# A change to a kernel

A Trainium2 kernel in Tile. Each change is traced through the code before it is run; then its result is given, and at the end why.

## The inputs

The reference program's inputs, by name, type and shape:

~~~text
x: float32 [16, 256, 256]
ctx_1024: float32 [16, 256, 256]
mask_BxS2_bk1: bool [16, 256]
L0_attn_A: float32 [64, 64]
L0_attn_Bm: float32 [256, 64]
L0_attn_W_imp: float32 [256, 64]
L0_attn_W_router: float32 [64, 256]
L0_attn_compress: float32 [64, 256, 128]
L0_attn_K: float32 [8192, 128]
L0_attn_V: float32 [8192, 256]
L0_xattn_Wq: float32 [256, 1024]
L0_xattn_Wkv: float32 [256, 2048]
L0_xattn_Wo: float32 [1024, 256]
L0_xattn_bo: float32 [256]
L0_ffn_controller: float32 [256, 32, 4]
L0_ffn_f1: float32 [256, 32, 4, 32]
L0_ffn_bias: float32 [32, 4, 32]
L0_ffn_f2: float32 [32, 4, 32, 256]
~~~

## The kernel

This version passes the check below.

~~~python
from contextlib import ExitStack
from functools import partial
import concourse.bass as bass
import concourse.tile as tile
from concourse import mybir
from concourse._compat import with_exitstack
F32 = mybir.dt.float32
FR = mybir.dt.float32r
BF = mybir.dt.bfloat16
U32 = mybir.dt.uint32
U8 = mybir.dt.uint8
AF = mybir.ActivationFunctionType
ALU = mybir.AluOpType
AX = mybir.AxisListType
PSUM = bass.MemoryType.PSUM
DRAM = bass.MemoryType.DRAM
B, S, D, T = 16, 256, 256, 4096
NT = T // 128
R, NC, NK, SD = 128, 64, 8192, 64
H, DH = 16, 64
NQ = 0
E5 = 148.4131591025766
EM5 = 0.006737946999085467
@with_exitstack
def decoder(ctx, tc, x, xT, cT, mT, A, AT, Bm, WiT, WrT, comp, KT, V, Wq, Wkv, Wo, bo,
            ctl, f1, fb, f2, ident, tie, bd4, out):
    nc = tc.nc
    vec, act, pool, pe, sp = nc.vector, nc.scalar, nc.gpsimd, nc.tensor, nc.sync
    def mm3(ps, lh, ll, rh, rl, start, stop):
        pe.matmul(ps, lh, rh, start=start, stop=False)
        pe.matmul(ps, lh, rl, start=False, stop=False)
        return pe.matmul(ps, ll, rh, start=False, stop=stop)
    cst = ctx.enter_context(tc.tile_pool(name="cst", bufs=1))
    dr = ctx.enter_context(tc.tile_pool(name="dr", bufs=1, space=DRAM))
    idt = cst.tile([128, 128], F32, name="idt")
    sp.dma_start(idt, ident)
    mhalf = cst.tile([128, 1], F32, name="mhalf")
    pool.memset(mhalf, -0.5)
    scd = dr.tile([128, 4096], F32, name="scd")
    wks = dr.tile([128, 2, 2, 2048], F32, name="wks")
    x1d = [dr.tile([256, D], F32, name=f"x1d{b}") for b in range(B)]
    x1td = [dr.tile([128, 2, S], F32, name=f"x1td{b}") for b in range(B)]
    khd = [dr.tile([2, 64, H, S], F32, name=f"khd{p}") for p in range(B // 2)]
    vsd = [dr.tile([512, 1024], F32, name=f"vsd{p}") for p in range(B // 2)]
    x2d = [dr.tile([256, D], F32, name=f"x2d{b}") for b in range(B)]
    pmd = [dr.tile([128, 256], F32, name=f"pmd{b}") for b in range(B)]
    qd = [dr.tile([4, 128, 512], F32, name=f"qd{b}") for b in range(NQ)]
    zd = [dr.tile([8, 256], F32, name=f"zd{m}") for m in range(2 * B)]
    def ln_stats(y, sm):
        st = sm.tile([128, 6], F32, name="ln_st", tag="ln_st")
        vec.bn_stats(st, y)
        mv = sm.tile([128, 2], F32, name="ln_mv", tag="ln_mv")
        vec.bn_aggr(mv, st)
        rs = sm.tile([128, 1], F32, name="ln_rs", tag="ln_rs")
        pool.tensor_scalar(rs, mv[:, 1:2], 1e-5, None, ALU.add)
        pool.tensor_tensor(rs, rs, mhalf, ALU.pow)
        return mv, rs
    def ln_apply(dst, y, st):
        vec.tensor_scalar(dst, y, st[0][:, 0:1], st[1], ALU.subtract, ALU.mult)
    def layernorm(dst, y, sm):
        ln_apply(dst, y, ln_stats(y, sm))
    def split(hdst, ldst, f):
        act.copy(hdst, f)
        pool.tensor_tensor(ldst, f, hdst, ALU.subtract)
    sc = cst.tile([128, 2, 128], F32, name="sc")
    xb = cst.tile([128, 2, 256], F32, name="xb")
    def load_xb(b):
        sp.dma_start(xb, xT[:, b * 256:(b + 1) * 256].rearrange("(c p) s -> p c s", p=128))
    def load_sc(b, src):
        v = src.rearrange("(q c b) (k r) -> c b q k r", c=2, b=B, r=128)
        return [sp.dma_start(sc[:, dc, :], v[dc, b]) for dc in range(2)][1]
    def routing(KTh, KTl):
        with ExitStack() as es:
            ent = lambda **k: es.enter_context(tc.tile_pool(**k))
            p1 = ent(name="p1", bufs=1)
            cp = ent(name="cmp", bufs=5)
            kp = ent(name="kst", bufs=2)
            ps_c = ent(name="ps_c", bufs=2, space=PSUM)
            ps_r = ent(name="ps_r", bufs=2, space=PSUM)
            ps_a = ent(name="ps_a", bufs=1, space=PSUM)
            ps_s = ent(name="ps_s", bufs=2, space=PSUM)
            bank = lambda p, tag: p.tile([128, 512], F32, name=tag, tag=tag)
            Tk = p1.tile([128, 2, 2, 64], F32, name="sq")
            for a in range(2):
                sp.dma_start(Tk[0:64, 0, a], A)
                sp.dma_start(Tk[0:64, 1, a], AT)
            for a in range(2):
                sp.dma_start(Tk[64:128, 0, a], A)
            bm = p1.tile([128, 2, 64], F32, name="bm")
            sp.dma_start(bm, Bm.rearrange("(c p) n -> p c n", p=128))
            wr = p1.tile([128, 2, 64], F32, name="wr")
            sp.dma_start(wr, WrT.rearrange("(c p) n -> p c n", p=128))
            xf = p1.tile([128, 8, 2, 512], F32, name="xf")
            xl = xf.rearrange("p g c t -> p (g c t)")
            for g in range(8):
                sp.dma_start(xf[:, g], xT[:, g * 512:(g + 1) * 512].rearrange("(c p) t -> p c t", p=128))
            wit = p1.tile([64, 256], F32, name="wit")
            sp.dma_start(wit, WiT)
            hpm = p1.tile([128, 2, 16, 32], F32, name="hpm")
            pool.memset(hpm, 0.0)
            w2 = p1.tile([128, 32], F32, name="w2")
            pool.memset(w2, 0.0)
            def load_comp(c, cf=None):
                if cf is None:
                    cf = cp.tile([128, 2048], F32, name="cf")
                sp.dma_start(cf, comp[:, c * 2048:(c + 1) * 2048])
                cfs.append(cf)
            cfs = []
            for c in range(5):
                load_comp(c)
            sq = [Tk]
            for k in range(7):
                t0 = sq[-1]
                ps = bank(ps_c, "chain")
                pe.matmul(ps[:, 0:128], t0[0:64, 1], t0[0:64, 0].rearrange("p a e -> p (a e)"), start=True, stop=True)
                pe.matmul(ps[:, 128:256], t0[0:64, 0], t0[0:64, 1].rearrange("p a e -> p (a e)"), start=True, stop=True)
                t1 = p1.tile([128, 2, 2, 64], F32, name=f"sq{k}")
                vec.tensor_copy(t1, ps[:, 0:256].rearrange("p (x a e) -> p x a e", x=2, a=2))
                sq.append(t1)
            sk = []
            for k in range(4):
                p, pp = sq[2 * k], sq[2 * k + 1]
                t = p1.tile([128, 2, 64], F32, name=f"sk{k}")
                ps = bank(ps_a, "hps")
                pe.matmul(ps[0:64, 0:64], pp[0:64, 1, 0], p[0:64, 0, 0], start=True, stop=True)
                act.copy(t[0:64, 0], ps[0:64, 0:64])
                act.copy(t[64:128, 0], pp[64:128, 0, 0])
                act.copy(t[0:64, 1], p[0:64, 0, 0])
                act.copy(t[64:128, 1], idt[64:128, 64:128])
                sk.append(t)
            u = p1.tile([128, 2048], F32, name="u0")
            for g in range(8):
                ps = bank(ps_s, "scp")
                for dc in range(2):
                    for a in range(2):
                        pe.matmul(ps[a * 64:(a + 1) * 64, 0:256], bm[:, dc, :], xf[:, g, dc, a::2],
                                  start=(dc == 0), stop=(dc == 1))
                (vec.tensor_copy if g % 2 else act.copy)(u[:, g * 256:(g + 1) * 256], ps[:, 0:256])
            hT = p1.tile([64, 16], F32, name="hT")
            last = {}
            u0 = u
            for k in range(4):
                n = 2048 >> (2 * k + 2)
                ps = bank(ps_a, "vps")
                v = u.rearrange("p (n f) -> p n f", f=4) if k < 3 else u.rearrange("p (n f) -> p n f", f=2)
                nh = 2 if k == 0 else 1
                for hf in range(nh):
                    m = slice(hf * n // nh, (hf + 1) * n // nh)
                    for l in range(2):
                        for a in range(2 if k < 3 else 1):
                            mm = pe.matmul(ps[a * 64:(a + 1) * 64, m] if k < 3 else ps[0:64, 0:16], sk[k][:, l, :],
                                      v[:, m, 2 * a + l] if k < 3 else v[:, :, l], start=(l == 0), stop=(l == 1))
                    last[k] = mm
                    if k < 3:
                        if hf == 0:
                            u = p1.tile([128, n], F32, name=f"u{k + 1}")
                            u1 = u if k == 0 else u1
                        vec.tensor_copy(u[:, m], ps[:, m])
                    else:
                        vec.tensor_copy(hT, ps[0:64, 0:16])
            er = p1.tile([128, NT, 64], F32, name="er")
            mx = p1.tile([128, NT], F32, name="mx")
            def prefer(g, after):
                rt = bank(ps_r, "rt")
                with tc.issue_after(after.ins):
                    for dc in range(2):
                        for a in range(2):
                            pe.matmul(rt[a * 64:(a + 1) * 64, :], wr[:, dc, :], xf[:, g * 2 + a, dc, :],
                                      start=(dc == 0), stop=(dc == 1))
                rs = p1.tile([128, 512], F32, name="rs", bufs=2)
                act.copy(rs, rt)
                rp = bank(ps_c, "chain")
                with tc.issue_after(after.ins):
                    for k in range(4):
                        pe.transpose(rp[:, k * 128:(k + 1) * 128], rs[:, k * 128:(k + 1) * 128], idt)
                rv = rp.rearrange("p (k a n) -> p a k n", a=2, n=64)
                m_ = mx[:, g * 8:g * 8 + 8].rearrange("p (a k) -> p a k", a=2)
                e_ = er[:, g * 8:g * 8 + 8, :].rearrange("p (a k) n -> p a k n", a=2)
                vec.tensor_reduce(m_, rv, AX.X, ALU.max)
                vec.tensor_tensor(e_, rv, m_.unsqueeze(3).broadcast_to([128, 2, 4, 64]), ALU.subtract)
                ex = act.activation(e_, e_, AF.Exp)
                vec.tensor_reduce(m_, e_, AX.X, ALU.add)
                return ex
            prefer(0, last[1])
            prefer(1, last[3])
            hpp = bank(ps_a, "hps")[:, 0:32].rearrange("p (c b) -> p c b", b=16)
            for dc in range(2):
                pe.matmul(hpp[:, dc, :], wit[:, dc * 128:(dc + 1) * 128], hT, start=True, stop=True)
            vec.tensor_copy(hpm.rearrange("p c (j i) q -> p c j (i q)", j=4)[:, :, :, 0:100:33],
                            hpp.rearrange("p c (j i) -> p c j i", i=4))
            ips = bank(ps_a, "vps")
            for i in range(4):
                for dc in range(2):
                    for j in range(4):
                        b = j * 4 + i
                        mm = pe.matmul(ips[j * 32:(j + 1) * 32, 0:256], hpm[:, dc, b, :], xf[:, b // 2, dc, (b % 2) * 256:(b % 2) * 256 + 256],
                                  start=(i == 0 and dc == 0), stop=(i == 3 and dc == 1), tile_position=(0, j * 32))
            nm = p1.tile([128, 1], F32, name="nm")
            vec.tensor_reduce(nm, ips[:, 0:256], AX.X, ALU.max)
            vec.tensor_scalar(nm, nm, -1.0, None, ALU.mult)
            il = u1[:, 0:256]
            ss = p1.tile([128, 1], F32, name="ss")
            act.activation(il, ips[:, 0:256], AF.Exp, bias=nm, accum_out=ss)
            load_comp(5, u0)
            prefer(2, mm)
            ex = prefer(3, mm)
            load_xb(0)
            load_comp(6, xl[:, 4096:6144])
            load_comp(7, xl[:, 6144:8192])
            for c in range(8):
                kf = kp.tile([128, 1024], F32, name="kf", bufs=3)
                sl = slice(c * 1024, c * 1024 + 1024)
                sp.dma_start(kf, KT[:, sl])
                with tc.issue_after(ex.ins):
                    act.copy(KTh[:, sl], kf)
                pool.tensor_tensor(KTl[:, sl], kf, KTh[:, sl], ALU.subtract)
            vec.reciprocal(mx, mx)
            tps = bank(ps_a, "hps")
            for hf in range(2):
                pe.transpose(tps[:, hf * 128:(hf + 1) * 128], il[:, hf * 128:(hf + 1) * 128], idt)
            vec.tensor_tensor(hpm.rearrange("p h (j i) q -> p h j (i q)", j=4)[:, :, :, 0:100:33],
                              tps[:, 0:256].rearrange("p (h j i) -> p h j i", h=2, j=4)[:, :, :, 0:4],
                              mx.rearrange("p (j i h) -> p h j i", h=2, i=4), ALU.mult)
            nps = bank(ps_a, "vps")
            for i in range(4):
                for hf in range(2):
                    for j in range(4):
                        b = j * 4 + i
                        pe.matmul(nps[j * 32:(j + 1) * 32, 0:64], hpm[:, hf, b, :], er[:, b * 2 + hf, :],
                                  start=(i == 0 and hf == 0), stop=(i == 3 and hf == 1), tile_position=(0, j * 32))
            nw = p1.tile([128, 2, 64], F32, name="nw")
            rn = p1.tile([128, 1], F32, name="rn")
            vec.tensor_reduce(rn, nps[:, 0:64], AX.X, ALU.add)
            vec.scalar_tensor_tensor(rn, ss, 1e-8, rn, ALU.mult, ALU.add)
            vec.reciprocal(rn, rn)
            vec.tensor_scalar(nw, nps[:, 0:64].unsqueeze(1).broadcast_to([128, 2, 64]), rn, None, ALU.mult)
            wps = bank(ps_a, "hps")
            pe.transpose(wps[:, 0:128], nw.rearrange("p a n -> p (a n)"), idt)
            for g in range(2):
                r = slice(g * 64, g * 64 + 64)
                vec.tensor_copy(w2[r, g * 16:g * 16 + 16].rearrange("n (j i) -> n j i", i=4),
                                wps[r, 0:128].rearrange("n (j q) -> n j q", j=4)[:, :, 0:4])
            for c in range(8):
                so = xl[:, c * 512:(c + 1) * 512]
                ps = bank(ps_s, "scp")
                for q in range(4):
                    pe.matmul(ps[q * 32:(q + 1) * 32, :], w2, cfs[c][:, q * 512:(q + 1) * 512], start=True, stop=True,
                              tile_position=(0, q * 32))
                if c % 2:
                    act.copy(so, ps)
                else:
                    vec.tensor_copy(so, ps)
                if c in (3, 7):
                    if c == 7:
                        load_sc(0, xl[:, 0:4096])
                    sl = slice(c * 512 - 1536, c * 512 + 512)
                    sp.dma_start(scd[:, sl], xl[:, sl])
    def layer_a(wqh, wql):
        with ExitStack() as es:
            ent = lambda **k: es.enter_context(tc.tile_pool(**k))
            kp = ent(name="a_k", bufs=1, side="right")
            KTh = kp.tile([128, NK], FR, name="KTh")
            KTl = kp.tile([128, NK], FR, name="KTl")
            routing(KTh, KTl)
            ssp = [ent(name=f"a_s{k}", bufs=1) for k in range(2)]
            wp = ent(name="a_w", bufs=2)
            gp = ent(name="a_g", bufs=12)
            tp = ent(name="a_t", bufs=1)
            sm = ent(name="a_sm", bufs=6)
            psS = ent(name="psS", bufs=2, space=PSUM)
            psP = ent(name="psP", bufs=2, space=PSUM)
            psQ = ent(name="psQ", bufs=1, space=PSUM)
            psT = ent(name="psT", bufs=1, space=PSUM)
            def evac(ps):
                f = tp.tile([128, 512], F32, name="sf", bufs=4)
                act.copy(f, ps)
                return f
            cts = [None]
            vw_ = {}
            def wkv_unit(c):
                f = tp.tile([128, 512], F32, name="sf", bufs=4)
                t = tp.tile([128, 2, 512], FR, name="st", bufs=1)
                dc, o = c // 4, (c % 4) * 512
                with tc.issue_after(scl[1].ins):
                    sp.dma_start(f, Wkv[dc * 128:(dc + 1) * 128, o:o + 512])
                with tc.issue_after(ev[0].ins):
                    split(t[:, 0, :], t[:, 1, :], f)
                sp.dma_start(wks[:, :, dc, o:o + 512], t.bitcast(F32))
            def wq_unit(c):
                f = tp.tile([128, 512], F32, name="sf", bufs=4)
                dc, o = c // 2, (c % 2) * 512
                sp.dma_start(f, Wq[dc * 128:(dc + 1) * 128, o:o + 512])
                split(wqh[:, dc, o:o + 512], wql[:, dc, o:o + 512], f)
            def load_pair(p):
                cth = tp.tile([128, 2, 512], FR, name="cth")
                ctl_ = tp.tile([128, 2, 512], FR, name="ctl")
                for dc in range(2):
                    f = tp.tile([128, 512], F32, name="sf", bufs=4)
                    sp.dma_start(f, cT[dc * 128:(dc + 1) * 128, p * 512:(p + 1) * 512])
                    split(cth[:, dc, :], ctl_[:, dc, :], f)
                cts[0] = cth, ctl_
            def k_unit(p, c):
                cth, ctl_ = cts[0]
                w = wp.tile([128, 2, 2, 128], FR, name="kw")
                sp.dma_start(w.bitcast(F32), wks[:, :, :, c * 128:(c + 1) * 128])
                ps = psP.tile([128, 512], F32, name="pj")
                for dc in range(2):
                    mm3(ps, w[:, 0, dc, :], w[:, 1, dc, :], cth[:, dc, :], ctl_[:, dc, :], dc == 0, dc == 1)
                f = evac(ps).rearrange("q (b s) -> q b s", b=2)
                for hp in range(2):
                    sp.dma_start(khd[p][:, :, 2 * c + hp, :].rearrange("b d s -> d b s"), f[hp * 64:(hp + 1) * 64])
            def v_unit(p, c, tt):
                cth, ctl_ = cts[0]
                if tt == 0:
                    vw_[c] = wp.tile([128, 2, 2, 256], FR, name="vw")
                    sp.dma_start(vw_[c].bitcast(F32), wks[:, :, :, 1024 + c * 256:1280 + c * 256])
                w = vw_[c]
                ps = psP.tile([128, 512], F32, name="pj")
                for k in range(2):
                    tk = slice(tt * 256 + k * 128, tt * 256 + k * 128 + 128)
                    for dc in range(2):
                        mm3(ps[:, k * 256:(k + 1) * 256], cth[:, dc, tk], ctl_[:, dc, tk],
                            w[:, 0, dc, :], w[:, 1, dc, :], dc == 0, dc == 1)
                f = evac(ps)
                sp.dma_start(vsd[p][tt * 256:(tt + 1) * 256, c * 256:(c + 1) * 256].rearrange("(k q) n -> q k n", q=128),
                             f.rearrange("q (k n) -> q k n", k=2))
            def make_q(b):
                if b:
                    load_xb(b)
                    scl[b] = load_sc(b, scd)
                ps = psQ.tile([128, 512], F32, name="pq")
                for dc in range(2):
                    pe.matmul(ps[:, 0:256], sc[:, dc, :], xb[:, dc, :], start=(dc == 0), stop=(dc == 1))
                qh = tp.tile([128, 256], FR, name="qh", bufs=2)
                ql = tp.tile([128, 256], FR, name="ql", bufs=2)
                qf = tp.tile([128, 256], F32, name="qf")
                act.copy(qf, ps[:, 0:256])
                split(qh, ql, qf)
                qs[b] = qh, ql
            sqr = 1.0 / (float(R) ** 0.5)
            qs, s_, g_, y_, scl, ev, sl_, x1T = {}, {}, {}, {}, {}, {}, {}, {}
            def score_chunk(n, c):
                qh, ql = qs[n // 2]
                tk = slice((n % 2) * 128, (n % 2) * 128 + 128)
                if c == 0:
                    s_[n] = ssp[n % 2].tile([128, NK], F32, name="s")
                ps = psS.tile([128, 1024], F32, name="ss")
                for k in range(2):
                    o = slice(c * 1024 + k * 512, c * 1024 + k * 512 + 512)
                    sl_[n, c] = mm3(ps[:, k * 512:(k + 1) * 512], qh[:, tk], ql[:, tk], KTh[:, o], KTl[:, o], True, True)
                ev[n] = act.copy(s_[n][:, c * 1024:(c + 1) * 1024], ps)
            def topk_max(n):
                s = s_[n]
                m8 = sm.tile([128, 8], F32, name="m8")
                vec.max(m8, s)
                w = sm.tile([128, 8], F32, name="w")
                nm = sm.tile([128, 1], F32, name="nm")
                act.mul(nm, m8[:, 0:1], -sqr)
                sw = sm.tile([128, 1], F32, name="sw")
                act.activation(w, m8, AF.Exp, bias=nm, scale=sqr, accum_out=sw)
                g_[n] = m8, w, sw
            def topk_index(n):
                m8, w, sw = g_[n]
                i8 = sm.tile([128, 8], U32, name="i8")
                vec.max_index(i8, m8, s_.pop(n))
                vec.reciprocal(sw, sw)
                act.activation(w, w, AF.Copy, scale=sw)
                gs = []
                for k in range(8):
                    g = gp.tile([128, D], F32, name="g")
                    pool.indirect_dma_start(out=g, out_offset=None, in_=V,
                                            in_offset=bass.IndirectOffsetOnAxis(ap=i8[:, k:k + 1], axis=0))
                    gs.append(g)
                g_[n] = gs, w
            def load_x(n):
                y_[n] = tp.tile([128, D], F32, name="y", bufs=3)
                sp.dma_start(y_[n], x[n * 128:n * 128 + 128, :])
            def combine(n):
                gs, w = g_.pop(n)
                y = y_[n]
                if n == N - 1:
                    for k in range(8):
                        vec.scalar_tensor_tensor(y, gs[k], w[:, k:k + 1], y, ALU.mult, ALU.add)
                else:
                    for k in range(8):
                        act.activation(gs[k], gs[k], AF.Copy, scale=w[:, k:k + 1])
                        if k:
                            pool.tensor_tensor(gs[0], gs[0], gs[k], ALU.add)
                    pool.tensor_tensor(y, y, gs[0], ALU.add)
                sq = gs[1]
                st = sm.tile([128, 4], F32, name="lst")
                act.activation(sq, y, AF.Copy, scale=-1.0 / D, accum_out=st[:, 0:1])
                act.activation(sq, y, AF.Square, bias=st[:, 0:1], accum_out=st[:, 1:2])
                pool.tensor_scalar(st[:, 1:2], st[:, 1:2], 1.0 / D, 1e-5, ALU.mult, ALU.add)
                pool.tensor_tensor(st[:, 1:2], st[:, 1:2], mhalf, ALU.pow)
                act.activation(st[:, 2:3], st[:, 0:1], AF.Copy, scale=st[:, 1:2])
                y_[n] = y, st
            def finish(n):
                b, tt = n // 2, n % 2
                tk = slice(tt * 128, tt * 128 + 128)
                y, st = y_.pop(n)
                act.activation(y, y, AF.Identity, scale=st[:, 1:2], bias=st[:, 2:3])
                sp.dma_start(x1d[b][tk, :], y)
                ps = psT.tile([128, 512], F32, name="pt")
                for dc in range(2):
                    pe.transpose(ps[:, dc * 128:(dc + 1) * 128], y[:, dc * 128:(dc + 1) * 128], idt)
                f = tp.tile([128, 2, 128], F32, name="x1f", bufs=1)
                act.copy(f, ps[:, 0:256].rearrange("p (c t) -> p c t", c=2))
                sp.dma_start(x1td[b][:, :, tk], f)
            def q_unit(b, g):
                if g == 0:
                    f = tp.tile([128, 512], F32, name="sf", bufs=4)
                    sp.dma_start(f, x1td[b].rearrange("p c t -> p (c t)"))
                    x1T[b] = [tp.tile([128, 2, 256], FR, name=f"x1T{l}", bufs=1) for l in range(2)]
                    split(*x1T[b], f.rearrange("p (c t) -> p c t", c=2))
                xh, xl = x1T[b]
                ps = psP.tile([128, 512], F32, name="pj")
                for c in range(2):
                    w = slice((2 * g + c) * 128, (2 * g + c) * 128 + 128)
                    for dc in range(2):
                        mm3(ps[:, c * 256:(c + 1) * 256], wqh[:, dc, w], wql[:, dc, w], xh[:, dc, :], xl[:, dc, :], dc == 0, dc == 1)
                sp.dma_start(qd[b][g], evac(ps))
            make_q(0)
            for c in range(8):
                score_chunk(0, c)
            make_q(1)
            N = 2 * B
            nq = [0]
            qpos = lambda n: () if n < 5 or n >= N or nq[0] >= 4 * NQ else (4,) if n >= 40 else (4,)
            for n in range(N + 2):
                fill = []
                if n < N:
                    topk_max(n)
                    if n == 0:
                        for c in range(8):
                            wkv_unit(c)
                    if 1 <= n < 5:
                        wq_unit(n - 1)
                    if n % 4 == 0:
                        load_pair(n // 4)
                    p, r = n // 4, n % 4
                    units = [partial(k_unit, p, c) for c in range(8)]
                    for c in range(4):
                        units[4 * c + 2:4 * c + 2] = [partial(v_unit, p, c, 0), partial(v_unit, p, c, 1)]
                    o = (0, 3, 7, 11, 16)
                    fill = units[o[r]:o[r + 1]]
                for c in range(8):
                    if n + 1 < N:
                        score_chunk(n + 1, c)
                    if fill and c in (1,2,3,5,7):
                        g = sl_.get((n + 1 - 0, c))
                        with tc.issue_after(g.ins) if g else ExitStack():
                            fill.pop(0)()
                    if c in qpos(n):
                        with tc.issue_after(sl_[n + 1, c].ins) if n + 1 < N else ExitStack():
                            q_unit(*divmod(nq[0], 4))
                        nq[0] += 1
                    if c == 5:
                        if 0 <= n - 2 < N:
                            finish(n - 2)
                        if 0 <= n - 1 < N:
                            load_x(n - 1)
                        if n < N:
                            topk_index(n)
                while fill:
                    fill.pop(0)()
                if 0 <= n - 1 < N:
                    combine(n - 1)
                if n % 2 == 1 and (n + 1) // 2 + 1 < B:
                    make_q((n + 1) // 2 + 1)
    def layer_b(wqh, wql):
        with ExitStack() as es:
            ent = lambda **k: es.enter_context(tc.tile_pool(**k))
            lp = ent(name="b_l", bufs=3, side="right")
            ep = ent(name="b_e", bufs=4, side="right")
            e1 = ent(name="b_e1", bufs=2)
            cb = ent(name="b_c", bufs=1)
            ez = ent(name="b_ez", bufs=7)
            up = ent(name="b_u", bufs=3)
            cw = ent(name="b_cw", bufs=1)
            op = ent(name="b_o", bufs=2)
            sm = ent(name="b_sm", bufs=2)
            psE = ent(name="psE", bufs=4, space=PSUM)
            psA = ent(name="psA", bufs=2, space=PSUM)
            psQ = ent(name="psQ", bufs=1, space=PSUM)
            psO = ent(name="psO", bufs=1, space=PSUM)
            mu = cb.tile([128, 2, 16], U8, name="mu")
            sp.dma_start(mu, mT.rearrange("(c p) b -> p c b", p=128))
            ub = cb.tile([128, 2, 16], F32, name="ub")
            vec.tensor_copy(ub, mu)
            vec.tensor_scalar(ub, ub, E5 - EM5, EM5, ALU.mult, ALU.add)
            vts = []
            for k in range(2):
                vts.append(cb.tile([128, 2, 512], F32, name=f"v{k}"))
            on = cb.tile([128, 2, 32], F32, name="on")
            pool.memset(on, 0.0)
            for r in range(2):
                pool.memset(on[:, r, r * 16:r * 16 + 16], 1.0)
            qk, uz_, o_, x1_, z_, x1T, es_ = {}, {}, {}, {}, {}, {}, {}
            def load_batch(b):
                xh = e1.tile([128, 2, 256], FR, name="x1Th")
                xl = e1.tile([128, 2, 256], FR, name="x1Tl")
                xf = e1.tile([128, 2, 256], F32, name="x1Tf", bufs=1)
                sp.dma_start(xf, x1td[b])
                split(xh, xl, xf)
                x1T[b] = xh, xl
            def load_x1(b):
                x1 = op.tile([128, 2, D], F32, name="x1", bufs=3)
                sp.dma_start(x1, x1d[b].rearrange("(c p) d -> p c d", p=128))
                pool.tensor_tensor(x1, x1, bob.unsqueeze(1).broadcast_to([128, 2, D]), ALU.add)
                x1_[b] = x1
            def load_quarter(i):
                b, g = i // 4, i % 4
                p, k = b // 2, b % 2
                if g == 0 and b >= NQ:
                    load_batch(b)
                hs = slice(g * 4, g * 4 + 4)
                rows = slice(0, 64), slice(64, 128)
                k1 = lp.tile([128, 4, 256], FR, name="k1")
                k2 = lp.tile([128, 2, 256], FR, name="k2")
                kf = lp.tile([128, 4, 256], F32, name="kf", bufs=2)
                kg = lp.tile([128, 2, 256], F32, name="kg", bufs=2)
                kh = lp.tile([128, 2, 256], FR, name="kh", bufs=1)
                for hp in range(2):
                    sp.dma_start(kf[rows[hp]], khd[p][k, :, hs, :])
                for hp in range(2):
                    sp.dma_start(kg[rows[hp]], khd[p][k, :, g * 4 + hp:g * 4 + 4:2, :])
                act.copy(k1, kf)
                split(kh, k2, kg)
                q1 = lp.tile([128, 2, 2, 256], FR, name="q1")
                if b < NQ:
                    ps = lp.tile([128, 512], F32, name="qf", bufs=2)
                    sp.dma_start(ps, qd[b][g])
                else:
                    xh, xl = x1T[b]
                    ps = psQ.tile([128, 512], F32, name="pq")
                    for c in range(2):
                        w = slice((2 * g + c) * 128, (2 * g + c) * 128 + 128)
                        for dc in range(2):
                            mm3(ps[:, c * 256:(c + 1) * 256], wqh[:, dc, w], wql[:, dc, w], xh[:, dc, :], xl[:, dc, :], dc == 0, dc == 1)
                pv = ps.rearrange("p (c s) -> p c s", c=2)
                for hp in range(2):
                    act.copy(q1[rows[hp], hp], pv[rows[hp]])
                for hp in range(2):
                    vec.tensor_tensor(q1[rows[1 - hp], hp], pv[rows[hp]], q1[rows[hp], hp], ALU.subtract)
                qk[i] = q1, k1, k2
            def load_v(m):
                b, g = m // 2, m % 2
                p, o = b // 2, (b % 2) * 256
                sp.dma_start(vts[m % 2], vsd[p][o:o + 256, g * 512:(g + 1) * 512].rearrange("(c j) n -> j c n", j=128))
            def scores(m, pr):
                b = m // 2
                q1, k1, k2 = qk[2 * m + pr // 2]
                pq = pr % 2
                e = ep.tile([128, 1024], F32, name="e")
                pss = [psE.tile([128, 2, 256], F32, name=f"sps{a}", bufs=2) for a in range(2)]
                for jc in range(2):
                    j = slice(jc * 128, jc * 128 + 128)
                    for hp in range(2):
                        pe.matmul(pss[hp][:, jc, :], k1[:, pq * 2 + hp, j], q1[:, hp, pq, :], start=True, stop=False)
                    for hp in range(2):
                        hs = slice(hp * 64, hp * 64 + 64)
                        pe.matmul(pss[hp][:, jc, :], k2[hs, pq, j], q1[hs, hp, pq, :], start=False, stop=True)
                for hp in range(2):
                    act.activation(e.rearrange("p (c a s) -> p a c s", c=2, a=2)[:, hp], pss[hp], AF.Exp, scale=DH ** -0.5)
                for jc in range(2):
                    w = e[:, jc * 512:(jc + 1) * 512]
                    vec.tensor_scalar(w, w, ub[:, jc, b:b + 1], EM5, ALU.min, ALU.max)
                es = ez.tile([128, 512], F32, name="es")
                pool.tensor_tensor(es, e[:, 0:512], e[:, 512:1024], ALU.add)
                return e, es
            def weigh(m, pr, e, es):
                v = vts[m % 2]
                if pr == 0:
                    uz_[m] = up.tile([128, 4, 256], F32, name="uz")
                    es_[m] = []
                es_[m].append(es)
                av = psA.tile([128, 512], F32, name="av")
                for jc in range(2):
                    for hp in range(2):
                        h = pr * 2 + hp
                        pe.matmul(av[hp * 64:(hp + 1) * 64, 0:256], v[:, jc, h * 64:(h + 1) * 64],
                                  e[:, jc * 512 + hp * 256:jc * 512 + hp * 256 + 256], start=(jc == 0), stop=(jc == 1))
                if pr == 3:
                    for r in range(2):
                        for q in range(4):
                            pe.matmul(av[q * 32:(q + 1) * 32, 256:512], on[:, r, :],
                                      es_[m][q % 2 * 2 + r][:, (q // 2) * 256:(q // 2) * 256 + 256],
                                      start=(r == 0), stop=(r == 1), tile_position=(0, q * 32))
                act.copy(uz_[m][:, pr, :], av[:, 0:256])
                if pr == 3:
                    es_.pop(m)
                    zr = up.tile([128, 256], F32, name="zr", bufs=2)
                    vec.reciprocal(zr, av[:, 256:512])
                    sp.dma_start(zd[m], zr[0:128:16, :])
                    z_[m] = op.tile([128, 4, 256], F32, name="rz", bufs=2)
                    for hp in range(2):
                        sp.dma_start(z_[m][hp * 64:hp * 64 + 64].rearrange("p a s -> p (a s)"),
                                     zd[m][hp * 4:hp * 4 + 4, :].rearrange("(o a) s -> o (a s)", o=1).broadcast_to([64, 1024]))
            def norm(m):
                oh = op.tile([128, 4, 256], FR, name="oh", bufs=3)
                ol = op.tile([128, 4, 256], FR, name="ol", bufs=3)
                of = op.tile([128, 4, 256], F32, name="of", bufs=1)
                vec.tensor_tensor(of, uz_.pop(m), z_.pop(m), ALU.mult)
                split(oh, ol, of)
                o_[m] = oh, ol
            tl_ = {}
            def tail(b, qt):
                x1 = x1_[b]
                halves = [o_[2 * b], o_[2 * b + 1]]
                if qt == 0:
                    tl_[b] = [op.tile([128, 2, 256], FR, name="x2Th", bufs=1), op.tile([128, 2, 256], FR, name="x2Tl", bufs=1)], []
                ts_ = slice(qt * 128, qt * 128 + 128)
                ps = psO.tile([128, 512], F32, name="po")
                for c in range(8):
                    oh, ol = halves[c // 4]
                    mm3(ps[:, 0:256], oh[:, c % 4, ts_], ol[:, c % 4, ts_], woh[:, c, :], wol[:, c, :], c == 0, c == 7)
                y = op.tile([128, D], F32, name="y")
                vec.tensor_tensor(y, ps[:, 0:256], x1[:, qt, :], ALU.add)
                layernorm(y, y, sm)
                tl_[b][1].append(y)
            def tail_t(b, qt):
                x2T, ys = tl_[b]
                y = ys[qt]
                ts_ = slice(qt * 128, qt * 128 + 128)
                sp.dma_start(x2d[b][ts_, :], y)
                pt = psO.tile([128, 512], F32, name="po")
                for dc in range(2):
                    pe.transpose(pt[:, dc * 128:(dc + 1) * 128], y[:, dc * 128:(dc + 1) * 128], idt)
                ptv = pt[:, 0:256].rearrange("p (c t) -> p c t", c=2)
                act.copy(x2T[0][:, :, ts_], ptv)
                vec.tensor_tensor(x2T[1][:, :, ts_], ptv, x2T[0][:, :, ts_], ALU.subtract)
            def tail_r(b):
                x2T, _ = tl_.pop(b)
                ps = psO.tile([128, 512], F32, name="po")
                for dc in range(2):
                    mm3(ps[:, 0:256], cth[:, dc, :], ctl_[:, dc, :], x2T[0][:, dc, :], x2T[1][:, dc, :], dc == 0, dc == 1)
                lg = op.tile([128, 8, 32], F32, name="lg", bufs=1)
                vec.tensor_tensor(lg, ps[:, 0:256].rearrange("p (g t) -> p g t", t=32),
                                  tieb.unsqueeze(1).broadcast_to([128, 8, 32]), ALU.add)
                gm = sm.tile([128, 8], F32, name="gm")
                vec.tensor_reduce(gm, lg, AX.X, ALU.max)
                vec.tensor_tensor(lg, lg, gm.unsqueeze(2).broadcast_to([128, 8, 32]), ALU.is_equal)
                sp.dma_start(pmd[b], lg.rearrange("p g t -> p (g t)"))
            M = 2 * B
            pend = []
            jobs = {}
            for m in range(M):
                jobs.setdefault(4 * m + 10, []).append(partial(norm, m))
            for b in range(B):
                for k, f in enumerate((partial(tail, b, 0), partial(tail, b, 1), partial(tail_t, b, 0), partial(tail_t, b, 1),
                                       partial(tail_r, b))):
                    jobs.setdefault(8 * b + 15 + k, []).append(f)
            for i in range(2):
                load_quarter(i)
            load_v(0)
            for i in range(4 * M + 20):
                m, pr = i // 4, i % 4
                if i == 3:
                    cth = cw.tile([128, 2, 128], FR, name="cth")
                    ctl_ = cw.tile([128, 2, 128], FR, name="ctl")
                    f = e1.tile([128, 1024], F32, name="e")
                    fv = f[:, 0:256].rearrange("p (c n) -> p c n", c=2)
                    sp.dma_start(fv, ctl.rearrange("(c p) n -> p c n", p=128))
                    act.copy(cth, fv)
                    vec.tensor_tensor(ctl_, fv, cth, ALU.subtract)
                    bob = cw.tile([128, D], F32, name="bob")
                    sp.dma_start(bob, bo.rearrange("(a d) -> a d", a=1).broadcast_to([128, D]))
                    tieb = cw.tile([128, 32], F32, name="tieb")
                    sp.dma_start(tieb, tie.rearrange("(a d) -> a d", a=1).broadcast_to([128, 32]))
                    woh = cw.tile([128, 8, 256], FR, name="woh")
                    wol = cw.tile([128, 8, 256], FR, name="wol")
                    for c in range(2):
                        f = e1.tile([128, 1024], F32, name="e")
                        fv = f.rearrange("p (c n) -> p c n", c=4)
                        sp.dma_start(fv, Wo[c * 512:(c + 1) * 512, :].rearrange("(c p) n -> p c n", p=128))
                        act.copy(woh[:, 4 * c:4 * c + 4, :], fv)
                        vec.tensor_tensor(wol[:, 4 * c:4 * c + 4, :], fv, woh[:, 4 * c:4 * c + 4, :], ALU.subtract)
                if i % 8 == 7 and i // 8 < B:
                    load_x1(i // 8)
                if i % 2 == 0 and i // 2 + 2 < 2 * M:
                    load_quarter(i // 2 + 2)
                if pr == 2 and m + 1 < M:
                    load_v(m + 1)
                if m < M:
                    pend.append((m, pr) + scores(m, pr))
                if len(pend) > 2 or (m >= M and pend):
                    weigh(*pend.pop(0))
                for j in jobs.pop(i, []):
                    j()
    def layer_f():
        with ExitStack() as es:
            ent = lambda **k: es.enter_context(tc.tile_pool(**k))
            dps = [ent(name=f"f_d{eh}", bufs=1, side="right") for eh in range(2)]
            pp = ent(name="f_p", bufs=1, side="right")
            wa = ent(name="f_a", bufs=3)
            wk = ent(name="f_w", bufs=4)
            sm = ent(name="f_sm", bufs=3)
            dd = ent(name="f_dd", bufs=1)
            psX = ent(name="psX", bufs=4, space=PSUM)
            psT = ent(name="psT", bufs=2, space=PSUM)
            psI = ent(name="psI", bufs=2, space=PSUM)
            m4 = wa.tile([128, 4], F32, name="m4", bufs=1)
            sp.dma_start(m4, bd4)
            fbt = wa.tile([128, 32], F32, name="fbt", bufs=1)
            sp.dma_start(fbt, fb)
            pm_, x2_, xs_, dsp_, dd_, w_, y_ = {}, {}, {}, {}, {}, {}, {}
            def load_x2(b):
                x2_[b] = wa.tile([128, 2, D], F32, name="x2")
                sp.dma_start(x2_[b], x2d[b].rearrange("(c p) d -> p c d", p=128))
            def disp(h, ehs, i):
                t = h * 16 + i
                b, c = t // 2, t % 2
                tk = slice(c * 128, c * 128 + 128)
                if i == 0:
                    for eh in ehs:
                        dsp_[h, eh] = dps[eh].tile([128, 2, 64, 64], F32, name="dsp")
                if c == 0:
                    if b not in pm_:
                        pm_[b] = pp.tile([128, 256], F32, name=f"pm{b}")
                        sp.dma_start(pm_[b], pmd[b])
                    load_x2(b)
                xs = wa.tile([128, 2, D], FR, name="xs")
                split(xs[:, 0], xs[:, 1], x2_[b][:, c])
                n = 64 * len(ehs)
                er = slice(ehs[0] * 64, ehs[0] * 64 + n)
                pt = psT.tile([128, 512], F32, name="pt")
                pe.transpose(pt[:, 0:n], pm_[b][er, tk], idt[er, er])
                bdt = wa.tile([128, 4, 128], FR, name="bdt", bufs=2)
                bd_ = bdt.rearrange("p g e -> p (g e)")[:, 0:4 * n].rearrange("p (g e) -> p g e", g=4)
                vec.tensor_tensor(bd_, pt[:, 0:n].unsqueeze(1).broadcast_to([128, 4, n]),
                                  m4.unsqueeze(2).broadcast_to([128, 4, n]), ALU.mult)
                if len(ehs) == 1:
                    ps = psX.tile([128, 2, 256], F32, name="px")
                    pss = [ps[:, dc] for dc in range(2)]
                else:
                    pss = [psX.tile([128, 512], F32, name="px") for dc in range(2)]
                for dc in range(2):
                    for hl in range(2):
                        pe.matmul(pss[dc], xs[:, hl, dc * 128:(dc + 1) * 128], bd_.rearrange("p g e -> p (g e)"),
                                  start=(hl == 0), stop=(hl == 1))
                if len(ehs) == 1:
                    src = ps.rearrange("p c (g e) -> p c e g", g=4)
                    dst = dsp_[h, ehs[0]][:, :, :, i * 4:i * 4 + 4]
                    if i % 2:
                        vec.tensor_copy(dst, src)
                    else:
                        act.copy(dst, src)
                else:
                    for dc in range(2):
                        for eh in range(2):
                            src = pss[dc].rearrange("p (g e) -> p e g", g=4)[:, eh * 64:eh * 64 + 64]
                            dst = dsp_[h, eh][:, dc, :, i * 4:i * 4 + 4]
                            if dc and i % 4:
                                vec.tensor_copy(dst, src)
                            else:
                                act.copy(dst, src)
            def load_w(h, k2):
                f1t = wk.tile([128, 2, 256], F32, name="f1t")
                sp.dma_start(f1t, f1[:, k2 * 256:(k2 + 1) * 256].rearrange("(c p) n -> p c n", p=128))
                f2t = wk.tile([128, 2, D], F32, name="f2t")
                sp.dma_start(f2t, f2[k2 * 256:(k2 + 1) * 256, :].rearrange("(c p) n -> p c n", p=128))
                w_[h, k2] = f1t, f2t
            def ffn(h, k2):
                eh = k2 // 8
                dsp = dsp_[h, eh]
                if k2 == 0:
                    dd_[h] = dd.tile([128, 64, D], F32, name="dd")
                f1t, f2t = w_.pop((h, k2))
                ps = psI.tile([128, 2, 64], F32, name="pi", padded_shape=[128, 2, 256])
                for c in range(2):
                    for e in range(4):
                        o = c * 128 + e * 32
                        for dc in range(2):
                            pe.matmul(ps[e * 32:(e + 1) * 32, c, :], f1t[:, dc, o:o + 32],
                                      dsp[:, dc, (k2 % 8) * 8 + c * 4 + e, :], start=(dc == 0), stop=(dc == 1),
                                      tile_position=(0, e * 32))
                inn = wk.tile([128, 2, 64], F32, name="inn", bufs=2)
                bd = wk.tile([128, 2, 2, 4, 32], F32, name="bd", bufs=2)
                for c in range(2):
                    act.activation(inn[:, c], ps[:, c, :], AF.Relu, bias=fbt[:, k2 * 2 + c:k2 * 2 + c + 1])
                    vec.tensor_tensor(bd[:, c], inn[:, c].rearrange("p (g a) -> p a g", a=2).unsqueeze(2).broadcast_to([128, 2, 4, 32]),
                                      m4.unsqueeze(1).unsqueeze(3).broadcast_to([128, 2, 4, 32]), ALU.mult)
                it = wk.tile([128, 2, 2, D], F32, name="it", bufs=3)
                for c in range(2):
                    pq = psX.tile([128, 512], F32, name="px")
                    for gh in range(2):
                        pe.matmul(pq[:, gh * 256:(gh + 1) * 256], bd[:, c, gh].rearrange("p e g -> p (e g)"), f2t[:, c, :],
                                  start=True, stop=True)
                    src = pq.rearrange("p (a d) -> p a d", a=2)
                    if c:
                        act.copy(it[:, c], src)
                    else:
                        vec.tensor_copy(it[:, c], src)
                    kb = k2 * 2 + c
                    sp.dma_start(dd_[h][kb * 4:kb * 4 + 4], it[:, c])
            def combine(h, j):
                b = h * 8 + j
                load_x2(b)
                y = wk.tile([128, 2, D], F32, name="y", bufs=3)
                ps = psT.tile([128, 512], F32, name="pt")
                for c in range(2):
                    for g in range(4):
                        o = c * 128 + g * 32
                        pe.matmul(ps[g * 32:(g + 1) * 32, c * 256:c * 256 + 256], pm_[b][:, o:o + 32],
                                  dd_[h][:, j * 8 + c * 4 + g, :], start=True, stop=True, tile_position=(0, g * 32))
                vec.tensor_tensor(y, ps.rearrange("p (c d) -> p c d", c=2), x2_[b], ALU.add)
                mv = sm.tile([128, 2, 2], F32, name="f_mv")
                for c in range(2):
                    st = sm.tile([128, 6], F32, name="f_st")
                    vec.bn_stats(st, y[:, c])
                    vec.bn_aggr(mv[:, c], st)
                rs = sm.tile([128, 2, 2], F32, name="f_rs")
                pool.tensor_scalar(rs[:, :, 0], mv[:, :, 1], 1e-5, None, ALU.add)
                pool.tensor_tensor(rs[:, :, 0], rs[:, :, 0], mhalf.broadcast_to([128, 2]), ALU.pow)
                pool.tensor_tensor(rs[:, :, 1], mv[:, :, 0], rs[:, :, 0], ALU.mult)
                pool.tensor_scalar(rs[:, :, 1], rs[:, :, 1], -1.0, None, ALU.mult)
                y_[b] = y, rs
            def store(h, j):
                b = h * 8 + j
                y, rs = y_.pop(b)
                for c in range(2):
                    act.activation(y[:, c], y[:, c], AF.Identity, scale=rs[:, c, 0:1], bias=rs[:, c, 1:2])
                sp.dma_start(out[b * 256:(b + 1) * 256, :].rearrange("(c p) d -> p c d", p=128), y)
            def comb(h, f=None):
                for j in range(9):
                    if j < 8:
                        combine(h, j)
                    if j:
                        store(h, j - 1)
                    if f:
                        f(j)
            ws = [(h, k) for h in range(2) for k in range(16)]
            nw = 0
            def run(h, k):
                nonlocal nw
                while nw < min(len(ws), h * 16 + k + 4):
                    load_w(*ws[nw])
                    nw += 1
                ffn(h, k)
            for i in range(16):
                disp(0, (0, 1), i)
            for k in range(8):
                run(0, k)
            for k in range(8, 16):
                run(0, k)
                disp(1, (0,), k - 8)
            comb(0, lambda j: disp(1, (0,), 8 + j) if j < 8 else None)
            for k in range(8):
                run(1, k)
                disp(1, (1,), 2 * k)
                disp(1, (1,), 2 * k + 1)
            for k in range(8, 16):
                run(1, k)
            comb(1)
    with tc.tile_pool(name="wq", bufs=1, side="right") as qp:
        wqh = qp.tile([128, 2, 1024], FR, name="wqh")
        wql = qp.tile([128, 2, 1024], FR, name="wql")
        layer_a(wqh, wql)
        layer_b(wqh, wql)
    layer_f()
def kernel(x, ctx_1024, mask_BxS2_bk1, L0_attn_A, L0_attn_Bm, L0_attn_W_imp, L0_attn_W_router, L0_attn_compress,
           L0_attn_K, L0_attn_V, L0_xattn_Wq, L0_xattn_Wkv, L0_xattn_Wo, L0_xattn_bo, L0_ffn_controller,
           L0_ffn_f1, L0_ffn_bias, L0_ffn_f2):
    import numpy as np
    import concourse.bacc as bacc
    from concourse.bass_utils import run_bass_kernel_spmd
    a = lambda v: np.asarray(v)
    x2 = a(x).reshape(T, D)
    host = {
        "x": x2,
        "xT": x2.T,
        "cT": a(ctx_1024).reshape(T, D).T,
        "mT": a(mask_BxS2_bk1).T,
        "A": a(L0_attn_A),
        "AT": a(L0_attn_A).T,
        "Bm": a(L0_attn_Bm),
        "WiT": a(L0_attn_W_imp).T,
        "WrT": a(L0_attn_W_router).T,
        "comp": a(L0_attn_compress).reshape(NC, 2, 4, 8, 512).transpose(1, 0, 3, 2, 4).reshape(128, 128 * 128),
        "KT": a(L0_attn_K).T,
        "V": a(L0_attn_V),
        "Wq": a(L0_xattn_Wq),
        "Wkv": a(L0_xattn_Wkv),
        "Wo": a(L0_xattn_Wo),
        "bo": a(L0_xattn_bo),
        "ctl": a(L0_ffn_controller).reshape(D, 128),
        "f1": a(L0_ffn_f1).reshape(D, 4096),
        "fb": a(L0_ffn_bias).reshape(32, 128).T,
        "f2": a(L0_ffn_f2).reshape(4096, D),
        "ident": np.eye(128, dtype=np.float32),
        "tie": np.linspace(0.0, 1e-06, 32, dtype=np.float32),
        "bd4": np.repeat(np.eye(4, dtype=np.float32), 32, axis=0),
    }
    nc = bacc.Bacc("TRN2", target_bir_lowering=False, num_devices=1)
    arrays, args = {}, []
    for name, v in host.items():
        v = np.ascontiguousarray(v)
        arrays[f"in_{name}_dram"] = v
        args.append(nc.dram_tensor(f"in_{name}_dram", v.shape, mybir.dt.from_np(v.dtype), kind="ExternalInput").ap())
    args.append(nc.dram_tensor("out_0_dram", (T, D), F32, kind="ExternalOutput").ap())
    with tile.TileContext(nc, schedule_with_timeline_sim=True) as tc:
        decoder(tc, *args)
    r = run_bass_kernel_spmd(nc, [arrays], core_ids=[0])
    return r.results[0]["out_0_dram"].reshape(B, S, D)
~~~

## The check

Each version is built for the chip and then run in the instruction-level simulator with its race detector on. The run must end, and the outputs must be finite and agree with the reference within bounds. A version can fail by a data race, a semaphore race, a deadlock, NaN or inf, wrong values, a read of memory that it has not written, or a refusal by the build. The simulator fills memory that was never written with NaN and refuses most reads of bytes that still belong to an earlier tile. Tile gives a tile its slot at its first write; tiles of one tag take their slots in the order in which the code first writes them, while other ready work may be reordered; a deadlock over slots is found when the kernel is built.

## Change 1, to the kernel above

~~~diff
--- before.py
+++ after.py
@@ -18,7 +18,7 @@
 NT = T // 128
 R, NC, NK, SD = 128, 64, 8192, 64
 H, DH = 16, 64
-NQ = 0
+NQ = 6
 E5 = 148.4131591025766
 EM5 = 0.006737946999085467
 @with_exitstack
@@ -426,7 +426,7 @@
             make_q(1)
             N = 2 * B
             nq = [0]
-            qpos = lambda n: () if n < 5 or n >= N or nq[0] >= 4 * NQ else (4,) if n >= 40 else (4,)
+            qpos = lambda n: () if n < 5 or n >= N or nq[0] >= 4 * NQ else ((0,6),(0,),(0,),())[n % 4]
             for n in range(N + 2):
                 fill = []
                 if n < N:
@@ -525,7 +525,7 @@
                     sp.dma_start(kf[rows[hp]], khd[p][k, :, hs, :])
                 for hp in range(2):
                     sp.dma_start(kg[rows[hp]], khd[p][k, :, g * 4 + hp:g * 4 + 4:2, :])
-                act.copy(k1, kf)
+                (vec.tensor_copy if b < NQ else act.copy)(k1, kf)
                 split(kh, k2, kg)
                 q1 = lp.tile([128, 2, 2, 256], FR, name="q1")
                 if b < NQ:
~~~

### Trace

1. The diff, hunk by hunk.
 - `NQ = 6`: `qd` becomes six DRAM tiles `[4,128,512]`. `q_unit` goes live in layer_a (tags `x1T0`, `x1T1`, `sf`, `pj`). In layer_b the `b < NQ` branch goes live (tag `qf`, 2 slots), and `load_batch` starts at b=6.
 - `qpos`: schedules the units at c=0 and 6, c=0, c=0, or never, by `n % 4`.
 - `k1` for b<6 is written by VectorE instead of ScalarE.

2. Are all 24 units issued? `qpos` is empty for n<5.
 - n=5 and n=6 give units 0 and 1, and n=7 none.
 - n=8 gives units 2 (c=0) and 3 (c=6), n=9 unit 4, n=10 unit 5. So each block of four n adds 4.
 - Counts: 2 after n=7, then 6, 10, 14, 18, 22 after n=11, 15, 19, 23, 27. At n=28, c=0 and c=6 bring it to 24.
 - The guard `nq[0] >= 4 * NQ` then stops it. `divmod(nq[0], 4)` covers every (b, g) of 0..5 × 0..3, so no `qd[b][g]` is left unwritten.

3. Is `x1td[b]` written before `q_unit(b, 0)` reads it? `finish(n - 2)` runs at c=5 of step n.
 - b=0: read at n=5 c=0; `finish(0)` and `finish(1)` were issued at n=2 and n=3.
 - b=1: unit 4 at n=9; `finish(3)` at n=5.
 - b=5: unit 20 at n=25; `finish(11)` at n=13.
 All producers precede the reads in the code, and Tile tracks the DRAM tile, so the load waits for the stores.

4. Are `wqh` and `wql` complete? `wq_unit(n - 1)` at n=1..4 does c=0..3: dc=0,0,1,1 with o=0,512,0,512. All four quarters precede n=5.

5. Shapes. `x1td[b]` flattens to [128,512], equal to `f`. `split` works on [128,2,256]. `ps` is [128,512], `evac` gives [128,512], and `qd[b][g]` is [128,512]. Its column order (c, s) is that of the `psQ` branch, so `pv` means the same thing. The second `start` in `ps` comes only after the first half's group has stopped, so clearing the bank's bits loses no open sum.

6. Can slots or order edges deadlock? `sl_[n + 1, c]` is set by `score_chunk(n + 1, c)` just before, and the last n is 28, so the key exists. The PE edge points backwards. `x1T0`/`x1T1` have one slot each; b=1 is written after the four units of b=0, which need nothing from b=1. The `sf` tiles are freed by splits or stores issued with them, and `pj` by the ScalarE copy. c=0 and c=6 do not coincide with `fill` positions 1,2,3,5,7. No cycle appears.

7. Layer_a space, in bytes: cst 3616 (idt 512, mhalf 32, sc 1024, xb 2048), wq 16384, KTh+KTl 65536, s 65536, a_w 12288, a_g 12288. a_t: sf 8192, st 4096, cth+ctl 8192, qh+ql 4096, qf 1024, y 3072, x1f 1024, x1T 4096, that is 33792. a_sm 1152. The total is 210592. The Trainium skill's SBUF page gives about 208 KiB usable, so about 2,200 remain.

8. Layer_b space: cst 3616, wq 16384. b_l: k1 12288, k2 6144, kf 8192, kg 4096, kh 2048, q1 12288, qf 4096, that is 49152. b_e 16384, b_e1 18432, b_c 8608, b_ez 14336, b_u 14336, b_cw 19584, b_o 50176, b_sm 256. The total is 211264, leaving about 1,600. It is tight, but b_l plus b_e is 65536, exactly the area that the KT tiles leave. PSUM banks are unchanged, 4+2+1+1 in layer_a and in layer_b.

9. Operands in layer_b. With `qf` in SBUF, `vec.tensor_tensor(q1[rows[1 - hp], hp], pv[rows[hp]], q1[rows[hp], hp], ...)` has two SBUF inputs. Both start at partition 0 or both at 64, so the different-quadrant hazard on the skill's VectorE page does not arise. Both halves of `q1` are written for each hp before the matmuls.

10. `k1` by `vec.tensor_copy`: F32 to FR in SBUF. VectorE already writes FR matmul operands (`wol`, `bd_`). `k2` comes from ScalarE's `kh`, so a rounding difference between the engines would leave a residue at FR rounding size; the Trainium skill does not say how each rounds. It is small against the softmax scores, and no reorder arises, since Tile waits on `kf` and `k1`.

11. For b>=6, `g == 0 and b >= NQ` still loads `x1T[b]` before its four quarters; b=6 starts at i=24. For b<6, `x1T` is not referenced.

12. The riskiest access is the read of `qd[b][g]`, closed by the count reaching 24 at n=28; next is SBUF space, which fits by about 1,600 bytes. No fault was found, so a pass is forecast, with the remaining doubt on the space margin.

Verdict before the run: it passes the check (chance of passing: 89 in 100).

### Result

The version passed the check.

## Why change 1 passed

A near version produced NaN or inf:

~~~text
NonfiniteError: qd7_153 has 65536 nan elements, 100%
~~~

From that version to this one:

~~~diff
--- before.py
+++ after.py
@@ -19,5 +19,5 @@
 R, NC, NK, SD = 128, 64, 8192, 64
 H, DH = 16, 64
-NQ = 9
+NQ = 6
 E5 = 148.4131591025766
 EM5 = 0.006737946999085467
@@ -427,5 +427,5 @@
             N = 2 * B
             nq = [0]
-            qpos = lambda n: () if n < 9 or n >= N or nq[0] >= 4 * NQ else ((0,6),(0,6),(0,),())[n % 4]
+            qpos = lambda n: () if n < 5 or n >= N or nq[0] >= 4 * NQ else ((0,6),(0,),(0,),())[n % 4]
             for n in range(N + 2):
                 fill = []
@@ -526,5 +526,5 @@
                 for hp in range(2):
                     sp.dma_start(kg[rows[hp]], khd[p][k, :, g * 4 + hp:g * 4 + 4:2, :])
-                vec.tensor_copy(k1, kf)
+                (vec.tensor_copy if b < NQ else act.copy)(k1, kf)
                 split(kh, k2, kg)
                 q1 = lp.tile([128, 2, 2, 256], FR, name="q1")
~~~

The easiest place to break was the schedule: layer_b reads `qd[b][g]` for every `b < NQ`, and only `q_unit`, called where `c in qpos(n)`, writes it. With `NQ = 6` there are 24 quarters. From n=5, `((0,6),(0,),(0,),())[n % 4]` gives 2 units by n=7 and 4 more per block of four n, so 22 by n=27. The two at n=28 make 24, four n short of `n >= N` with N = 32. The guard `nq[0] >= 4 * NQ` then stops the count.

The near version asked for 36 units with `NQ = 9` but began at n=9. Its `((0,6),(0,6),(0,),())` gives 3 by n=11, then 5 per block: 8, 13, 18, 23, and 28 at n=31. `divmod(nq[0], 4)` on 0..27 covers b=0..6, so all of `qd[7]` and `qd[8]` stayed unwritten while `b < NQ` still read them. The message fits: `qd7_153` is the first unwritten tile in read order, and 65536 elements is one `[128,512]` quarter, 100% NaN. The rule comes from the code (24 writers for 24 reads) together with the check's statement that unwritten memory is NaN. Lowering `NQ` and starting at n=5 close it.

The trace in hindsight. The forecast was right. Step 2 decided it by counting units to 24 at n=28, the very count in which the near version falls short (28 of 36). Step 3 adds that each `x1td[b]` is stored before it is read, and step 4 that the weights are complete.

The SBUF sums recount to 210592 and 211264 bytes. The pass settles, for the simulator, that both layers fit and that `k1` from VectorE keeps the values within bounds. Step 10 rested on unstated FR rounding of two engines; how the chip rounds there was not run.

To carry over. When a change moves work into an earlier phase by a schedule table, count the slots that the table yields before its loop ends and compare them with the number of tiles that the later phase reads.
